# Attention mask marking: pre-scaled source-score rows staged per row group by the vector engine, with a handshake between vector and scalar engines

A Trainium2 kernel in raw Bass, reviewed for correctness before it was run.

## The reference

~~~python
import numpy as np
import jax
import jax.numpy as jnp
def _softmax(x, axis=-1):
    return jax.nn.softmax(x, axis=axis)
def _gelu(x):
    return jax.nn.gelu(x, approximate=True)
def _silu(x):
    return jax.nn.silu(x)
def _sigmoid(x):
    return jax.nn.sigmoid(x)
def _layernorm(x, axis=-1, eps=1e-05):
    m = jnp.mean(x, axis=axis, keepdims=True)
    v = jnp.var(x, axis=axis, keepdims=True)
    return (x - m) / jnp.sqrt(v + eps)
def _scatter_add(tgt, idx, src, axis=0):
    return tgt.at[idx].add(src)
def _segment_sum(src, seg, n):
    return jax.ops.segment_sum(src, seg, n)
kernel_name = 'mk_adj_seq_d1_adj_r2_f25e41'
def setup_inputs(seed: int=0):
    np.random.seed(seed)
    _w = jnp.asarray
    def _rec_inputs():
        import jax
        import jax.numpy as jnp
        _gk = jax.random.key(seed)
        x = -0.0005207 + 1.001 * jax.random.normal(jax.random.fold_in(_gk, 1), (8192, 256), jnp.float32)
        _w = (1.0 + jnp.arange(8192, dtype=jnp.float32)) ** (-0.5)
        _w = _w / _w.mean()
        _pij = jnp.clip(0.000244141 * _w[:, None] * _w[None, :], 0.0, 1.0)
        _a = jax.random.uniform(jax.random.fold_in(_gk, 2), (8192, 8192)) < _pij
        adj = _a.astype(jnp.int32)
        return (x, adj)
    x, adj = _rec_inputs()
    def _L0_gnn_setup():
        import jax, jax.numpy as jnp
        import numpy as np
        N, DIM = (2048, 256)
        F_OUT = DIM // 8
        HID = int(DIM * 2.0)
        ALPHA = 0.2
        MASK_VAL = -9000000000000000.0
        def _layernorm(x, g, b, eps=1e-05):
            mu = x.mean(-1, keepdims=True)
            var = ((x - mu) ** 2).mean(-1, keepdims=True)
            return (x - mu) * jax.lax.rsqrt(var + eps) * g + b
        key = jax.random.key(seed)
        ks = jax.random.split(key, 8)
        x = jax.random.normal(ks[0], (N, DIM), jnp.float32)
        adj = jax.random.randint(ks[1], (N, N), 0, 2, jnp.int32)
        W = jax.random.normal(ks[2], (DIM, F_OUT), jnp.float32) * 0.1
        a = jax.random.normal(ks[3], (2 * F_OUT, 1), jnp.float32) * 0.1
        fc_w = jax.random.normal(ks[4], (DIM, F_OUT), jnp.float32) * 0.1
        fc_b = jnp.zeros((DIM,), jnp.float32)
        ln1_g = jnp.ones((DIM,), jnp.float32)
        ln1_b = jnp.zeros((DIM,), jnp.float32)
        ln2_g = jnp.ones((DIM,), jnp.float32)
        ln2_b = jnp.zeros((DIM,), jnp.float32)
        fc1_w = jax.random.normal(ks[5], (HID, DIM), jnp.float32) * 0.05
        fc1_b = jnp.zeros((HID,), jnp.float32)
        fc2_w = jax.random.normal(ks[6], (DIM, HID), jnp.float32) * 0.05
        fc2_b = jnp.zeros((DIM,), jnp.float32)
        return dict(x=x, adj=adj, W=W, a=a, fc_w=fc_w, fc_b=fc_b, ln1_g=ln1_g, ln1_b=ln1_b, ln2_g=ln2_g, ln2_b=ln2_b, fc1_w=fc1_w, fc1_b=fc1_b, fc2_w=fc2_w, fc2_b=fc2_b)
    _L0_gnn_all = _L0_gnn_setup()
    _L0_gnn_in = {k: v for k, v in _L0_gnn_all.items() if k in ('W', 'a', 'fc_w', 'fc_b', 'ln1_g', 'ln1_b', 'ln2_g', 'ln2_b', 'fc1_w', 'fc1_b', 'fc2_w', 'fc2_b')}
    del _L0_gnn_all
    return {'x': x, 'adj': adj, 'L0_gnn_W': _L0_gnn_in['W'], 'L0_gnn_a': _L0_gnn_in['a'], 'L0_gnn_fc_w': _L0_gnn_in['fc_w'], 'L0_gnn_fc_b': _L0_gnn_in['fc_b'], 'L0_gnn_ln1_g': _L0_gnn_in['ln1_g'], 'L0_gnn_ln1_b': _L0_gnn_in['ln1_b'], 'L0_gnn_ln2_g': _L0_gnn_in['ln2_g'], 'L0_gnn_ln2_b': _L0_gnn_in['ln2_b'], 'L0_gnn_fc1_w': _L0_gnn_in['fc1_w'], 'L0_gnn_fc1_b': _L0_gnn_in['fc1_b'], 'L0_gnn_fc2_w': _L0_gnn_in['fc2_w'], 'L0_gnn_fc2_b': _L0_gnn_in['fc2_b']}
def reference(x, adj, L0_gnn_W, L0_gnn_a, L0_gnn_fc_w, L0_gnn_fc_b, L0_gnn_ln1_g, L0_gnn_ln1_b, L0_gnn_ln2_g, L0_gnn_ln2_b, L0_gnn_fc1_w, L0_gnn_fc1_b, L0_gnn_fc2_w, L0_gnn_fc2_b):
    import jax
    import jax.numpy as jnp
    def _L0_gnn_ref(x, adj, W, a, fc_w, fc_b, ln1_g, ln1_b, ln2_g, ln2_b, fc1_w, fc1_b, fc2_w, fc2_b):
        import jax, jax.numpy as jnp
        import numpy as np
        N, DIM = (2048, 256)
        F_OUT = DIM // 8
        HID = int(DIM * 2.0)
        ALPHA = 0.2
        MASK_VAL = -9000000000000000.0
        def _layernorm(x, g, b, eps=1e-05):
            mu = x.mean(-1, keepdims=True)
            var = ((x - mu) ** 2).mean(-1, keepdims=True)
            return (x - mu) * jax.lax.rsqrt(var + eps) * g + b
        h = _layernorm(x, ln1_g, ln1_b)
        Wh = h @ W
        f_src = Wh @ a[:F_OUT, 0]
        f_dst = Wh @ a[F_OUT:, 0]
        e = f_src[:, None] + f_dst[None, :]
        e = jnp.where(e >= 0, e, ALPHA * e)
        att = jax.nn.softmax(jnp.where(adj > 0, e, MASK_VAL), axis=1)
        h_prime = att @ Wh
        attn_out = h_prime @ fc_w.T + fc_b
        x = x + attn_out
        h2 = _layernorm(x, ln2_g, ln2_b)
        m = jax.nn.gelu(h2 @ fc1_w.T + fc1_b, approximate=False)
        m = m @ fc2_w.T + fc2_b
        return x + m
    x = _L0_gnn_ref(x, adj, L0_gnn_W, L0_gnn_a, L0_gnn_fc_w, L0_gnn_fc_b, L0_gnn_ln1_g, L0_gnn_ln1_b, L0_gnn_ln2_g, L0_gnn_ln2_b, L0_gnn_fc1_w, L0_gnn_fc1_b, L0_gnn_fc2_w, L0_gnn_fc2_b)
    return x
_drawn_inputs = setup_inputs
def setup_inputs(seed=0):
    import zlib
    import numpy as np
    out = dict(_drawn_inputs(seed))
    spreads = {'L0_gnn_fc_b': (0.0, 0.1),
     'L0_gnn_ln1_g': (1.0, 0.2),
     'L0_gnn_ln1_b': (0.0, 0.1),
     'L0_gnn_ln2_g': (1.0, 0.2),
     'L0_gnn_ln2_b': (0.0, 0.1),
     'L0_gnn_fc1_b': (0.0, 0.1),
     'L0_gnn_fc2_b': (0.0, 0.1)}
    factors = {}
    for name, (base, spread) in spreads.items():
        noise = np.random.default_rng([zlib.crc32(name.encode()), seed]).standard_normal(out[name].shape)
        drawn = base * np.exp(spread * noise) if base else spread * noise
        out[name] = jnp.asarray(drawn.astype(out[name].dtype))
    for name, factor in factors.items():
        out[name] = (out[name] * factor).astype(out[name].dtype)
    return out
~~~

## The kernel before

This version passed the check below.

~~~python
from contextlib import ExitStack
import concourse.bass as bass
from concourse import mybir
F32 = mybir.dt.float32
BF16 = mybir.dt.bfloat16
ALU = mybir.AluOpType
ACT = mybir.ActivationFunctionType
AX_X = mybir.AxisListType.X
RMAX = bass.bass_isa.ReduceOp.max
P = 128
ALPHA = 0.2
EPS = 1e-5
PARTS = 3
STEEP = 2.0 ** 40
def build_gat(nc, x, adj, w, w_t, a_pair, fc_t, fc_b, ln1_gb, ln2_gb, fc1_t, fc1_b, fc2_t, fc2_b, out):
    N, DIM = x.shape
    F = w.shape[1]
    FO = F + 1
    HID = fc1_t.shape[1]
    KC = DIM // P
    HC = HID // P
    JB = N // P
    ROWS = 512
    RB = ROWS // P
    GROUPS = N // ROWS
    UNIT = 4
    UNITS = JB // UNIT
    CHUNKS = UNITS // 2
    CCOLS = N // CHUNKS
    RING = 4
    AHEAD = RING - 1
    W3 = PARTS * FO
    CONSTS = 6
    CONSTS_ALL = CONSTS + PARTS + 2
    NODE_STEPS = 7
    ATT_STEPS = 8
    BAT = 16
    x_v = x.rearrange("(n p) d -> p n d", p=P)
    adj_v = adj.rearrange("(n p) j -> p n j", p=P)
    out_v = out.rearrange("(n p) d -> p n d", p=P)
    with ExitStack() as ctx:
        def sb(name, shape, dt=F32):
            return ctx.enter_context(nc.sbuf_tensor(name, shape, dt))
        def pb(name, shape, dt=F32):
            return ctx.enter_context(nc.psum_tensor(name, shape, dt))
        def sem(name):
            return ctx.enter_context(nc.semaphore(name))
        w_aug = sb("w_aug", [P, KC, F + 2])
        w_src = sb("w_src", [P, KC, P])
        w_tr = sb("w_tr", [F, DIM])
        a_sd = sb("a_sd", [F, 2])
        fc_sb = sb("fc_sb", [F, DIM])
        fcb_row = sb("fcb_row", [P, DIM])
        fc2b_row = sb("fc2b_row", [P, DIM])
        ln1 = sb("ln1", [P, 2, KC])
        ln2 = sb("ln2", [P, 2, KC])
        fc1_sb = sb("fc1_sb", [P, KC, HID])
        fc1b = sb("fc1b", [P, HC])
        fc2_sb = sb("fc2_sb", [P, HC, DIM])
        ident = sb("ident", [P, P])
        identb = sb("identb", [P, P], BF16)
        ones_n = sb("ones_n", [P, P])
        fold3 = sb("fold3", [W3, FO])
        minus_half = sb("minus_half", [P, RB])
        eps = sb("eps", [P, RB])
        scratch = sb("scratch", [P, 1])
        wh = sb("wh", [P, JB, FO])
        sd = sb("sd", [P, 2, JB])
        s_rows = sb("s_rows", [P, N])
        steep_d = sb("steep_d", [P, JB])
        edge = sb("edge", [P, 2])
        edge_all = sb("edge_all", [P, 2])
        neg_d = sb("neg_d", [P, JB])
        d_shift = sb("d_shift", [P, JB])
        s_top = sb("s_top", [P, JB])
        s_guard = sb("s_guard", [P, JB])
        row_args = sb("row_args", [P, 2, JB])
        row_scale = sb("row_scale", [P, 2, JB])
        col_scale = sb("col_scale", [P, 2, JB])
        wh_sum = sb("wh_sum", [P, F])
        mean_row = sb("mean_row", [P, F])
        vals = [sb(f"vals{k}", [P, JB, W3], BF16) for k in range(2)]
        cut = [sb(f"cut{k}", [P, BAT, FO]) for k in range(2)]
        masks = [sb(f"masks{k}", [P, RB, CCOLS], BF16) for k in range(RING)]
        above = [sb(f"above{k}", [P, UNIT, ROWS], BF16) for k in range(2)]
        pos = [sb(f"pos{k}", [P, UNIT, ROWS], BF16) for k in range(2)]
        neg = [sb(f"neg{k}", [P, UNIT, ROWS], BF16) for k in range(2)]
        sums = sb("sums", [W3, 2, ROWS])
        scaled = [sb(f"scaled{k}", [P, RB, FO]) for k in range(2)]
        total = sb("total", [P, RB, FO])
        lonely = sb("lonely", [P, RB])
        lonely_mean = sb("lonely_mean", [P, RB, F])
        denom = sb("denom", [P, RB])
        inv_denom = sb("inv_denom", [P, RB])
        numer = sb("numer", [P, RB, F])
        att = sb("att", [P, RB, F])
        att_t = sb("att_t", [F, ROWS])
        x_in = [sb(f"x_in{k}", [P, RB, DIM]) for k in range(2)]
        x_fcb = x_in[1]
        x_mid = sb("x_mid", [P, RB, DIM])
        x_fc2b = sb("x_fc2b", [P, RB, DIM])
        h_n = sb("h_n", [P, RB, DIM])
        h_t = sb("h_t", [P, KC, ROWS])
        act_t = sb("act_t", [P, HC, ROWS])
        y_out = sb("y_out", [P, RB, DIM])
        stats = [sb(f"stats{k}", [P, RB, 6]) for k in range(2)]
        mean_var = [sb(f"mean_var{k}", [P, RB, 2]) for k in range(2)]
        var_eps = sb("var_eps", [P, RB])
        rstd = [sb(f"rstd{k}", [P, RB]) for k in range(2)]
        flipped = [pb(f"flipped{k}", [P, UNIT, ROWS], BF16) for k in range(2)]
        acc = [pb(f"acc{k}", [P, ROWS]) for k in range(2)]
        tail = [pb(f"tail{k}", [P, ROWS]) for k in range(2)]
        w_landed = sem("w_landed")
        gb_landed = sem("gb_landed")
        tail_w_landed = sem("tail_w_landed")
        x_landed = [sem(f"x_landed{k}") for k in range(2)]
        consts = sem("consts")
        wa_ready = sem("wa_ready")
        wa_saved = sem("wa_saved")
        stat_step = sem("stat_step")
        stats_done = sem("stats_done")
        rstd_step = sem("rstd_step")
        rstd_done = sem("rstd_done")
        normed = sem("normed")
        h_flipped = sem("h_flipped")
        h_t_done = sem("h_t_done")
        projected = sem("projected")
        s_saved = sem("s_saved")
        wh_saved = sem("wh_saved")
        node_step = sem("node_step")
        edges_local = sem("edges_local")
        edges_done = sem("edges_done")
        scales_ready = sem("scales_ready")
        wh_summed = sem("wh_summed")
        mean_ready = sem("mean_ready")
        mean_saved = sem("mean_saved")
        cut_step = sem("cut_step")
        vals_ready = sem("vals_ready")
        adj_landed = [sem(f"adj_landed{k}") for k in range(RING)]
        mask_ready = sem("mask_ready")
        chunk_flipped = sem("chunk_flipped")
        unit_flipped = sem("unit_flipped")
        above_ready = sem("above_ready")
        pos_ready = sem("pos_ready")
        neg_ready = sem("neg_ready")
        unit_added = sem("unit_added")
        sums_saved = sem("sums_saved")
        folded = sem("folded")
        att_step = sem("att_step")
        att_flipped = sem("att_flipped")
        att_t_ready = sem("att_t_ready")
        proj_ready = sem("proj_ready")
        x_fcb_ready = sem("x_fcb_ready")
        x_mid_ready = sem("x_mid_ready")
        stats2_step = sem("stats2_step")
        stats2_done = sem("stats2_done")
        rstd2_step = sem("rstd2_step")
        rstd2_done = sem("rstd2_done")
        x_fc2b_ready = sem("x_fc2b_ready")
        normed2 = sem("normed2")
        h2_flipped = sem("h2_flipped")
        h2_t_done = sem("h2_t_done")
        fc1_ready = sem("fc1_ready")
        gelu_done = sem("gelu_done")
        fc2_ready = sem("fc2_ready")
        y_ready = sem("y_ready")
        y_stored = sem("y_stored")
        x2_landed = sem("x2_landed")
        def over_groups(eng, body):
            body(0, first=True)
            with eng.Fori(1, GROUPS - 1) as g:
                body(g)
            body(GROUPS - 1, last=True)
        def over_pairs(eng, body):
            body(0, first=True)
            with eng.Fori(1, GROUPS // 2 - 1) as i:
                body(i)
            body(GROUPS // 2 - 1, last=True)
        block = ctx.enter_context(nc.Block())
        @block.sync
        def _(sp):
            def load_x(k, n):
                return sp.dma_start(x_in[k][:], x_v[:, bass.ds(n * RB, RB), :])
            load_x(0, 0).then_inc(x_landed[0], 16)
            sp.dma_start(w_aug[:, :, 0:F], w.rearrange("(c p) f -> p c f", p=P)).then_inc(w_landed, 16)
            sp.dma_start(w_tr[:], w_t).then_inc(w_landed, 16)
            sp.dma_start(a_sd[:], a_pair).then_inc(w_landed, 16)
            load_x(1, 1).then_inc(x_landed[1], 16)
            sp.dma_start(ln1[:], ln1_gb).then_inc(gb_landed, 16)
            sp.dma_start(ln2[:], ln2_gb).then_inc(gb_landed, 16)
            sp.dma_start(fc1b[:], fc1_b).then_inc(gb_landed, 16)
            sp.dma_start(fc_sb[:], fc_t).then_inc(tail_w_landed, 16)
            sp.dma_start(fc1_sb[:], fc1_t.rearrange("(c p) h -> p c h", p=P)).then_inc(tail_w_landed, 16)
            sp.dma_start(fc2_sb[:], fc2_t.rearrange("(c p) d -> p c d", p=P)).then_inc(tail_w_landed, 16)
            sp.dma_start(fcb_row[:], fc_b.to_broadcast([P, DIM])).then_inc(tail_w_landed, 16)
            sp.dma_start(fc2b_row[:], fc2_b.to_broadcast([P, DIM])).then_inc(tail_w_landed, 16)
            with sp.Fori(1, GROUPS // 2) as i:
                for k in range(2):
                    sp.wait_ge(normed, i * 2 + k - 1)
                    load_x(k, i * 2 + k).then_inc(x_landed[k], 16)
            def store(q, part):
                half = RB // 2
                sp.wait_ge(y_ready, q * 2 + part + 1)
                sp.dma_start(out_v[:, bass.ds(q * RB + part * half, half), :],
                             y_out[:, part * half:(part + 1) * half, :]).then_inc(y_stored, 16)
            def finish(q):
                sp.wait_ge(x_fcb_ready, q)
                load_x(0, q).then_inc(x2_landed, 16)
                store(q, 0)
                store(q, 1)
            sp.wait_ge(normed, GROUPS)
            with sp.Fori(0, GROUPS) as q:
                finish(q)
            sp.wait_ge(y_stored, 16 * 2 * GROUPS)
        @block.gpsimd
        def _(pool):
            def load_chunk(g, c):
                pool.dma_start(masks[c % RING][:], adj_v[:, bass.ds(g * RB, RB), c * CCOLS:(c + 1) * CCOLS])\
                    .then_inc(adj_landed[c % RING], 16)
            for c in range(AHEAD):
                load_chunk(0, c)
            nc.gpsimd.memset(ident[:], 0.0).then_inc(consts, 1)
            nc.gpsimd.memset(fold3[:], 0.0).then_inc(consts, 1)
            nc.gpsimd.memset(minus_half[:], -0.5).then_inc(consts, 1)
            nc.gpsimd.memset(eps[:], EPS).then_inc(consts, 1)
            nc.gpsimd.memset(wh[:], 1.0).then_inc(consts, 1)
            nc.gpsimd.memset(ones_n[:], 1.0 / N).then_inc(consts, 1)
            pool.wait_ge(consts, CONSTS)
            nc.gpsimd.affine_select(out=ident[:], in_=ident[:], compare_op=ALU.not_equal, fill=1.0,
                                    base=0, pattern=[[-1, P]], channel_multiplier=1).then_inc(consts, 1)
            for part in range(PARTS):
                nc.gpsimd.affine_select(out=fold3[:], in_=fold3[:], compare_op=ALU.not_equal, fill=1.0,
                                        base=-part * FO, pattern=[[-1, FO]], channel_multiplier=1)\
                    .then_inc(consts, 1)
                pool.wait_ge(consts, CONSTS + 2 + part)
            nc.gpsimd.tensor_copy(identb[:], ident[:]).then_inc(consts, 1)
            def inverse_deviation(step, base, mv, to, done):
                nc.gpsimd.tensor_tensor(var_eps[:], mv[:, :, 1], eps[:], ALU.add).then_inc(step, 1)
                pool.wait_ge(step, base + 1)
                nc.gpsimd.tensor_tensor(to[:], var_eps[:], minus_half[:], ALU.pow).then_inc(done, 1)
                pool.wait_ge(done, base + 1)
            with pool.Fori(0, GROUPS // 2) as i:
                for k in range(2):
                    pool.wait_ge(stats_done, i * 2 + k + 1)
                    inverse_deviation(rstd_step, i * 2 + k, mean_var[k], rstd[k], rstd_done)
            pool.wait_ge(edges_local, 2)
            nc.gpsimd.partition_all_reduce(edge_all[:], edge[:], P, RMAX).then_inc(edges_done, 1)
            pool.wait_ge(tail_w_landed, 5 * 16)
            def body(g, first=False, last=False):
                q = g - 1
                for c in range(CHUNKS):
                    if not (last and c + AHEAD >= CHUNKS):
                        if not (first and c == 0):
                            pool.wait_ge(chunk_flipped, g * CHUNKS + c)
                        ahead = c + AHEAD
                        load_chunk(g + ahead // CHUNKS, ahead % CHUNKS)
                    if not first:
                        finish_rows(q, c)
            def finish_rows(q, c):
                if c == 0:
                    pool.wait_ge(x2_landed, 16 * (q + 1))
                    pool.wait_ge(x_mid_ready, q)
                    nc.gpsimd.tensor_tensor(x_fcb[:], x_in[0][:],
                                            fcb_row[:].unsqueeze(1).to_broadcast([P, RB, DIM]),
                                            ALU.add).then_inc(x_fcb_ready, 1)
                if c == 2:
                    pool.wait_ge(stats2_done, q + 1)
                    inverse_deviation(rstd2_step, q, mean_var[0], rstd[0], rstd2_done)
                    pool.wait_ge(x_mid_ready, q + 1)
                    nc.gpsimd.tensor_tensor(x_fc2b[:], x_mid[:],
                                            fc2b_row[:].unsqueeze(1).to_broadcast([P, RB, DIM]),
                                            ALU.add).then_inc(x_fc2b_ready, 1)
            over_groups(pool, body)
            for c in range(CHUNKS):
                finish_rows(GROUPS - 1, c)
        def affine_flip(act, gb, ready):
            for c in range(KC):
                last = nc.scalar.activation(h_t[:, c, :], tail[c][:], ACT.Identity,
                                            bias=gb[:, 1, c:c + 1], scale=gb[:, 0, c:c + 1])
            last.then_inc(ready, 1)
        @block.scalar
        def _(act):
            act.wait_ge(gb_landed, 3 * 16)
            act.wait_ge(wa_ready, 1)
            for c in range(KC):
                nc.scalar.activation(w_aug[:, c, F:F + 2], tail[0][:, 2 * c:2 * c + 2], ACT.Copy)
                last = nc.scalar.activation(w_src[:, c, :], tail[1][:, c * P:(c + 1) * P], ACT.Copy)
            last.then_inc(wa_saved, 1)
            with act.Fori(0, GROUPS) as t:
                act.wait_ge(h_flipped, t + 1)
                affine_flip(act, ln1, h_t_done)
                act.wait_ge(projected, t + 1)
                nc.scalar.activation(s_rows[:, bass.ds(t * ROWS, ROWS)], acc[1][:], ACT.Copy)\
                    .then_inc(s_saved, 1)
            act.wait_ge(node_step, NODE_STEPS)
            nc.scalar.activation(col_scale[:, 0, :], d_shift[:], ACT.Exp)
            nc.scalar.activation(col_scale[:, 1, :], d_shift[:], ACT.Exp, scale=ALPHA)
            nc.scalar.activation(row_scale[:], row_args[:], ACT.Exp).then_inc(scales_ready, 1)
            def mark(g, u, U):
                for j in range(UNIT):
                    jb = u * UNIT + j
                    last = nc.scalar.activation(above[u % 2][:, j, :], s_rows[:, bass.ds(g * ROWS, ROWS)],
                                                ACT.Relu, bias=steep_d[:, jb:jb + 1], scale=STEEP)
                last.then_inc(above_ready, 1)
            def finish_rows(q, u):
                if u == 0:
                    act.wait_ge(unit_added, (q + 1) * UNITS)
                    act.wait_ge(folded, q)
                    for k in range(2):
                        last = nc.scalar.activation(sums[:, k, :], acc[k][0:W3, :], ACT.Copy)
                    last.then_inc(sums_saved, 1)
                if u == 3:
                    act.wait_ge(att_flipped, q + 1)
                    nc.scalar.activation(att_t[:], tail[1][0:F, :], ACT.Copy).then_inc(att_t_ready, 1)
                if u == 7:
                    act.wait_ge(h2_flipped, q + 1)
                    affine_flip(act, ln2, h2_t_done)
                if 8 <= u < 8 + HC:
                    m = u - 8
                    act.wait_ge(fc1_ready, q * HC + m + 1)
                    nc.scalar.activation(act_t[:, m, :], tail[m % 2][:], ACT.Gelu,
                                         bias=fc1b[:, m:m + 1]).then_inc(gelu_done, 1)
            def body(g, first=False, last=False):
                for u in range(UNITS):
                    if not (last and u == UNITS - 1):
                        free = g * UNITS + u if isinstance(g, int) else act.snap(g * UNITS + u)
                        act.wait_ge(node_step, NODE_STEPS)
                        if not (first and u == 0):
                            act.wait_ge(pos_ready, free)
                        nxt = u + 1
                        mark(g + nxt // UNITS, nxt % UNITS, None)
                    if not first:
                        finish_rows(g - 1, u)
            mark(0, 0, None)
            over_groups(act, body)
            for u in range(UNITS):
                finish_rows(GROUPS - 1, u)
        @block.tensor
        def _(pe):
            pe.wait_ge(w_landed, 3 * 16)
            for c in range(KC):
                nc.tensor.matmul(tail[0][:, 2 * c:2 * c + 2], w_tr[:, c * P:(c + 1) * P], a_sd[:],
                                 start=True, stop=True)
                last = nc.tensor.matmul(tail[1][:, c * P:(c + 1) * P], w_tr[:, c * P:(c + 1) * P],
                                        a_sd[:, 0:1].to_broadcast([F, P]), start=True, stop=True)
            last.then_inc(wa_ready, 1)
            pe.wait_ge(consts, CONSTS_ALL)
            pe.wait_ge(wa_saved, 1)
            def flip_rows(done):
                for c in range(KC):
                    for r in range(RB):
                        last = nc.tensor.transpose(tail[c][:, r * P:(r + 1) * P],
                                                   h_n[:, r, c * P:(c + 1) * P], ident[:])
                last.then_inc(done, 1)
            with pe.Fori(0, GROUPS) as t:
                pe.wait_ge(normed, t + 1)
                pe.wait_ge(h_t_done, t)
                flip_rows(h_flipped)
                pe.wait_ge(h_t_done, t + 1)
                pe.wait_ge(wh_saved, t)
                pe.wait_ge(s_saved, t)
                for r in range(RB):
                    for c in range(KC):
                        nc.tensor.matmul(acc[0][:, r * (F + 2):(r + 1) * (F + 2)],
                                         h_t[:, c, r * P:(r + 1) * P], w_aug[:, c, :],
                                         start=(c == 0), stop=(c == KC - 1))
                for c in range(KC):
                    last = nc.tensor.matmul(acc[1][:], w_src[:, c, :], h_t[:, c, :],
                                            start=(c == 0), stop=(c == KC - 1))
                last.then_inc(projected, 1)
            pe.wait_ge(wh_summed, 1)
            pe.wait_ge(h_t_done, GROUPS)
            nc.tensor.matmul(tail[0][:, 0:F], ones_n[:], wh_sum[:], start=True, stop=True).then_inc(mean_ready, 1)
            pe.wait_ge(mean_saved, 1)
            def flip(g, u):
                c = u // 2
                if u % 2 == 0:
                    pe.wait_ge(mask_ready, g * CHUNKS + c + 1)
                for j in range(UNIT):
                    col = (u % 2 * UNIT + j) * P
                    for r in range(RB):
                        last = nc.tensor.transpose(flipped[u % 2][:, j, r * P:(r + 1) * P],
                                                   masks[c % RING][:, r, col:col + P], identb[:])
                last.then_inc(unit_flipped, 1)
                if u % 2:
                    pe.wait_ge(unit_flipped, g * UNITS + u + 1)
                    pe.sem_inc(chunk_flipped, 1)
            def add(g, u):
                for k, side, ready in ((0, pos, pos_ready), (1, neg, neg_ready)):
                    pe.wait_ge(ready, g * UNITS + u + 1)
                    for j in range(UNIT):
                        jb = u * UNIT + j
                        last = nc.tensor.matmul(acc[k][0:W3, :], vals[k][:, jb, :], side[u % 2][:, j, :],
                                                start=(jb == 0), stop=(jb == JB - 1))
                last.then_inc(unit_added, 1)
            def finish_rows(q, u):
                if u == 1:
                    pe.wait_ge(sums_saved, q + 1)
                    pe.wait_ge(y_ready, 2 * q)
                    for r in range(RB):
                        for k in range(2):
                            last = nc.tensor.matmul(tail[0][:, (2 * r + k) * FO:(2 * r + k + 1) * FO],
                                                    sums[:, k, r * P:(r + 1) * P], fold3[:],
                                                    start=True, stop=True)
                    last.then_inc(folded, 1)
                if u == 3:
                    pe.wait_ge(att_step, (q + 1) * ATT_STEPS)
                    for r in range(RB):
                        last = nc.tensor.transpose(tail[1][0:F, r * P:(r + 1) * P], att[:, r, :], ident[:])
                    last.then_inc(att_flipped, 1)
                if u == 4:
                    pe.wait_ge(att_t_ready, q + 1)
                    for r in range(RB):
                        last = nc.tensor.matmul(tail[r // 2][:, r % 2 * DIM:(r % 2 + 1) * DIM],
                                                att_t[:, r * P:(r + 1) * P], fc_sb[:], start=True, stop=True)
                    last.then_inc(proj_ready, 1)
                if u == 7:
                    pe.wait_ge(normed2, q + 1)
                    flip_rows(h2_flipped)
                if 8 <= u < 8 + HC:
                    m = u - 8
                    pe.wait_ge(h2_t_done, q + 1)
                    if m >= 2:
                        pe.wait_ge(gelu_done, q * HC + m - 1)
                    for c in range(KC):
                        last = nc.tensor.matmul(tail[m % 2][:], fc1_sb[:, c, m * P:(m + 1) * P], h_t[:, c, :],
                                                start=(c == 0), stop=(c == KC - 1))
                    last.then_inc(fc1_ready, 1)
                if 12 <= u < 15:
                    pe.wait_ge(gelu_done, (q + 1) * HC)
                    for r in ((0,), (1,), (2, 3))[u - 12]:
                        for m in range(HC):
                            last = nc.tensor.matmul(tail[r // 2][:, r % 2 * DIM:(r % 2 + 1) * DIM],
                                                    act_t[:, m, r * P:(r + 1) * P], fc2_sb[:, m, :],
                                                    start=(m == 0), stop=(m == HC - 1))
                    if u > 12:
                        last.then_inc(fc2_ready, 1)
            def body(g, first=False, last=False):
                for u in range(UNITS):
                    if not (first and u < 2):
                        pe.wait_ge(neg_ready, g * UNITS + u - 1)
                    flip(g, u)
                    if u > 0:
                        if u == 1 and not first:
                            pe.wait_ge(sums_saved, g)
                        if first and (u - 1) % (BAT // UNIT) == 0:
                            pe.wait_ge(vals_ready, (u - 1) // (BAT // UNIT) + 1)
                        add(g, u - 1)
                    elif not first:
                        add(g - 1, UNITS - 1)
                    if not first:
                        finish_rows(g - 1, u)
            over_groups(pe, body)
            add(GROUPS - 1, UNITS - 1)
            pe.wait_ge(tail_w_landed, 5 * 16)
            for u in range(UNITS):
                finish_rows(GROUPS - 1, u)
        @block.vector
        def _(dve):
            def row_stats(xt, st, mv, step, base, done):
                for r in range(RB):
                    last = nc.vector.bn_stats(st[:, r, :], xt[:, r, :])
                last.then_inc(step, 1)
                dve.wait_ge(step, base + 1)
                nc.vector.memset(scratch[:], 0.0)
                for r in range(RB):
                    last = nc.vector.bn_aggr(mv[:, r, :], st[:, r, :])
                last.then_inc(done, 1)
            def normalise(xt, mv, rs, done):
                for r in range(RB):
                    last = nc.vector.tensor_scalar(h_n[:, r, :], xt[:, r, :], mv[:, r, 0:1], rs[:, r:r + 1],
                                                   ALU.subtract, ALU.mult)
                last.then_inc(done, 1)
            def stats_of(i, k):
                dve.wait_ge(x_landed[k], i * 16 + 16)
                row_stats(x_in[k], stats[k], mean_var[k], stat_step, i * 2 + k, stats_done)
            def save_nodes(t):
                dve.wait_ge(projected, t + 1)
                got = acc[0][:, 0:RB * (F + 2)].rearrange("p (r f) -> p r f", r=RB)
                nc.vector.tensor_copy(wh[:, bass.ds(t * RB, RB), 0:F], got[:, :, 0:F])
                nc.vector.tensor_copy(sd[:, :, bass.ds(t * RB, RB)],
                                      got[:, :, F:F + 2].rearrange("p r k -> p k r")).then_inc(wh_saved, 1)
            def pair(i, first=False, last=False):
                for k in range(2):
                    t = i * 2 + k
                    if not (last and k):
                        stats_of(i + k, 1 - k)
                    dve.wait_ge(rstd_done, t + 1)
                    dve.wait_ge(stats_done, t + 1)
                    if not (first and k == 0):
                        dve.wait_ge(h_flipped, t)
                    normalise(x_in[k], mean_var[k], rstd[k], normed)
                    if not (first and k == 0):
                        save_nodes(t - 1)
            dve.wait_ge(consts, CONSTS_ALL)
            stats_of(0, 0)
            over_pairs(dve, pair)
            save_nodes(GROUPS - 1)
            steps = [0]
            def node(ins):
                steps[0] += 1
                ins.then_inc(node_step, 1)
                dve.wait_ge(node_step, steps[0])
            dve.wait_ge(wh_saved, GROUPS)
            nc.vector.reduce_max(edge[:, 0:1], sd[:, 1, :], AX_X).then_inc(edges_local, 1)
            node(nc.vector.tensor_scalar(neg_d[:], sd[:, 1, :], -1.0, None, ALU.mult))
            nc.vector.reduce_max(edge[:, 1:2], neg_d[:], AX_X).then_inc(edges_local, 1)
            nc.vector.reduce_sum(wh_sum[:], wh[:, :, 0:F].rearrange("p n f -> p f n"), AX_X).then_inc(wh_summed, 1)
            node(nc.vector.tensor_scalar(steep_d[:], sd[:, 1, :], STEEP, None, ALU.mult))
            dve.wait_ge(edges_done, 1)
            node(nc.vector.tensor_scalar(d_shift[:], sd[:, 1, :], edge_all[:, 0:1], None, ALU.subtract))
            node(nc.vector.tensor_scalar(s_top[:], sd[:, 0, :], edge_all[:, 0:1], None, ALU.add))
            node(nc.vector.scalar_tensor_tensor(out=s_guard[:], in0=s_top[:], scalar=ALPHA, in1=s_top[:],
                                                op0=ALU.mult, op1=ALU.max))
            node(nc.vector.tensor_tensor(row_args[:, 0, :], s_top[:], s_guard[:], ALU.subtract))
            node(nc.vector.scalar_tensor_tensor(out=row_args[:, 1, :], in0=s_top[:], scalar=ALPHA,
                                                in1=s_guard[:], op0=ALU.mult, op1=ALU.subtract))
            assert steps[0] == NODE_STEPS
            dve.wait_ge(mean_ready, 1)
            nc.vector.tensor_copy(mean_row[:], tail[0][:, 0:F]).then_inc(mean_saved, 1)
            dve.wait_ge(scales_ready, 1)
            cuts = [0]
            def part(ins):
                cuts[0] += 1
                ins.then_inc(cut_step, 1)
                dve.wait_ge(cut_step, cuts[0])
            def cut_values(b):
                at = slice(b * BAT, (b + 1) * BAT)
                for k in range(2):
                    hi, mid, lo = (vals[k][:, at, n * FO:(n + 1) * FO] for n in range(PARTS))
                    part(nc.vector.tensor_tensor(cut[0][:], wh[:, at, :],
                                                 col_scale[:, k, at].unsqueeze(2).to_broadcast([P, BAT, FO]),
                                                 ALU.mult))
                    part(nc.vector.tensor_copy(hi, cut[0][:]))
                    part(nc.vector.tensor_tensor(cut[1][:], cut[0][:], hi, ALU.subtract))
                    part(nc.vector.tensor_copy(mid, cut[1][:]))
                    last = nc.vector.tensor_tensor(lo, cut[1][:], mid, ALU.subtract)
                    if k == 0:
                        part(last)
                    else:
                        last.then_inc(vals_ready, 1)
                        dve.wait_ge(vals_ready, b + 1)
            for b in range(JB // BAT):
                cut_values(b)
            def clean(g, c):
                dve.wait_ge(adj_landed[c % RING], (g * (CHUNKS // RING) + c // RING + 1) * 16)
                m = masks[c % RING]
                nc.vector.tensor_scalar(m[:], m[:], 0.0, 1.0, ALU.max, ALU.min).then_inc(mask_ready, 1)
            def finish_rows(q, u):
                if u == 2:
                    dve.wait_ge(folded, q + 1)
                    got = tail[0][:, 0:RB * 2 * FO].rearrange("p (r k f) -> p r k f", r=RB, k=2)
                    n = [0]
                    def step(ins):
                        n[0] += 1
                        ins.then_inc(att_step, 1)
                        dve.wait_ge(att_step, q * ATT_STEPS + n[0])
                    for k in range(2):
                        step(nc.vector.tensor_tensor(
                            scaled[k][:], got[:, :, k, :],
                            row_scale[:, k, bass.ds(q * RB, RB)].unsqueeze(2).to_broadcast([P, RB, FO]),
                            ALU.mult))
                    step(nc.vector.tensor_tensor(total[:], scaled[0][:], scaled[1][:], ALU.add))
                    step(nc.vector.tensor_scalar(lonely[:], total[:, :, F], 0.0, None, ALU.is_equal))
                    nc.vector.tensor_tensor(lonely_mean[:], lonely[:].unsqueeze(2).to_broadcast([P, RB, F]),
                                            mean_row[:].unsqueeze(1).to_broadcast([P, RB, F]), ALU.mult)
                    step(nc.vector.tensor_tensor(denom[:], total[:, :, F], lonely[:], ALU.add))
                    step(nc.vector.reciprocal(inv_denom[:], denom[:]))
                    step(nc.vector.tensor_tensor(numer[:], total[:, :, 0:F], lonely_mean[:], ALU.add))
                    step(nc.vector.tensor_tensor(att[:], numer[:],
                                                 inv_denom[:].unsqueeze(2).to_broadcast([P, RB, F]), ALU.mult))
                    assert n[0] == ATT_STEPS
                if u == 5:
                    dve.wait_ge(proj_ready, q + 1)
                    dve.wait_ge(x_fcb_ready, q + 1)
                    dve.wait_ge(x_fc2b_ready, q)
                    for k in range(2):
                        rows = slice(k * RB // 2, (k + 1) * RB // 2)
                        last = nc.vector.tensor_tensor(x_mid[:, rows, :],
                                                       tail[k][:].rearrange("p (r d) -> p r d", d=DIM),
                                                       x_fcb[:, rows, :], ALU.add)
                    last.then_inc(x_mid_ready, 1)
                    dve.wait_ge(x_mid_ready, q + 1)
                    row_stats(x_mid, stats[0], mean_var[0], stats2_step, q, stats2_done)
                if u == 7:
                    dve.wait_ge(rstd2_done, q + 1)
                    dve.wait_ge(stats2_done, q + 1)
                    normalise(x_mid, mean_var[0], rstd[0], normed2)
                if u in (14, 15):
                    k = u - 14
                    rows = slice(k * RB // 2, (k + 1) * RB // 2)
                    dve.wait_ge(fc2_ready, q * 2 + k + 1)
                    dve.wait_ge(x_fc2b_ready, q + 1)
                    dve.wait_ge(y_stored, q * 32)
                    nc.vector.tensor_tensor(y_out[:, rows, :], tail[k][:].rearrange("p (r d) -> p r d", d=DIM),
                                            x_fc2b[:, rows, :], ALU.add).then_inc(y_ready, 1)
            def body(g, first=False, last=False):
                for u in range(UNITS):
                    if u % 2 == 0 and not (last and u == UNITS - 2):
                        c = u // 2 + 1
                        clean(g + c // CHUNKS, c % CHUNKS)
                    if not first:
                        finish_rows(g - 1, u)
                    U = g * UNITS + u
                    dve.wait_ge(unit_flipped, U + 1)
                    dve.wait_ge(above_ready, U + 1)
                    if not (first and u < 2):
                        dve.wait_ge(unit_added, U - 1)
                    nc.vector.tensor_tensor(pos[u % 2][:], above[u % 2][:], flipped[u % 2][:], ALU.min)\
                        .then_inc(pos_ready, 1)
                    dve.wait_ge(pos_ready, U + 1)
                    nc.vector.tensor_tensor(neg[u % 2][:], flipped[u % 2][:], pos[u % 2][:], ALU.subtract)\
                        .then_inc(neg_ready, 1)
            clean(0, 0)
            over_groups(dve, body)
            for u in range(UNITS):
                finish_rows(GROUPS - 1, u)
def kernel(x, adj, L0_gnn_W, L0_gnn_a, L0_gnn_fc_w, L0_gnn_fc_b, L0_gnn_ln1_g, L0_gnn_ln1_b,
           L0_gnn_ln2_g, L0_gnn_ln2_b, L0_gnn_fc1_w, L0_gnn_fc1_b, L0_gnn_fc2_w, L0_gnn_fc2_b):
    import numpy as np
    import concourse.bacc as bacc
    from concourse.bass_utils import run_bass_kernel_spmd
    def columns(v):
        return np.asarray(v).reshape(-1, P).T
    laid = {
        "x": np.asarray(x),
        "adj": np.asarray(adj),
        "w": np.asarray(L0_gnn_W),
        "w_t": np.asarray(L0_gnn_W).T,
        "a_pair": np.asarray(L0_gnn_a).reshape(2, -1).T,
        "fc_t": np.asarray(L0_gnn_fc_w).T,
        "fc_b": np.asarray(L0_gnn_fc_b)[None, :],
        "ln1_gb": np.stack([columns(L0_gnn_ln1_g), columns(L0_gnn_ln1_b)], axis=1),
        "ln2_gb": np.stack([columns(L0_gnn_ln2_g), columns(L0_gnn_ln2_b)], axis=1),
        "fc1_t": np.asarray(L0_gnn_fc1_w).T,
        "fc1_b": columns(L0_gnn_fc1_b),
        "fc2_t": np.asarray(L0_gnn_fc2_w).T,
        "fc2_b": np.asarray(L0_gnn_fc2_b)[None, :],
    }
    nc = bacc.Bacc("TRN2", target_bir_lowering=False, num_devices=1)
    arrays, args = {}, []
    for name, v in laid.items():
        arrays[f"in_{name}"] = np.ascontiguousarray(v)
        args.append(nc.dram_tensor(f"in_{name}", v.shape, mybir.dt.from_np(v.dtype), kind="ExternalInput").ap())
    out = nc.dram_tensor("out", laid["x"].shape, F32, kind="ExternalOutput").ap()
    build_gat(nc, *args, out)
    r = run_bass_kernel_spmd(nc, [arrays], core_ids=[0])
    return r.results[0]["out"]
~~~

## The change

The scalar engine marks which pairs have a positive score by a steep Relu over the current 512 columns of `s_rows`. The change has the vector engine copy those columns once per group into a fixed buffer, `s_now`, already multiplied by `STEEP`. Each of the 64 activations of a group then reads a static address and needs no scale. A semaphore, `rows_taken`, tells the scalar engine that the next group's rows are in place, and `above_ready` tells the vector engine when the buffer may be overwritten. The repeated `node_step` waits and the snapped register in the scalar loop are dropped.

~~~diff
--- before.py
+++ after.py
@@ -66,8 +66,9 @@
         scratch = sb("scratch", [P, 1])
         wh = sb("wh", [P, JB, FO])
         sd = sb("sd", [P, 2, JB])
         s_rows = sb("s_rows", [P, N])
+        s_now = sb("s_now", [P, ROWS])
         steep_d = sb("steep_d", [P, JB])
         edge = sb("edge", [P, 2])
         edge_all = sb("edge_all", [P, 2])
         neg_d = sb("neg_d", [P, JB])
@@ -139,8 +140,9 @@
         adj_landed = [sem(f"adj_landed{k}") for k in range(RING)]
         mask_ready = sem("mask_ready")
         chunk_flipped = sem("chunk_flipped")
         unit_flipped = sem("unit_flipped")
+        rows_taken = sem("rows_taken")
         above_ready = sem("above_ready")
         pos_ready = sem("pos_ready")
         neg_ready = sem("neg_ready")
         unit_added = sem("unit_added")
@@ -295,13 +297,13 @@
             act.wait_ge(node_step, NODE_STEPS)
             nc.scalar.activation(col_scale[:, 0, :], d_shift[:], ACT.Exp)
             nc.scalar.activation(col_scale[:, 1, :], d_shift[:], ACT.Exp, scale=ALPHA)
             nc.scalar.activation(row_scale[:], row_args[:], ACT.Exp).then_inc(scales_ready, 1)
-            def mark(g, u, U):
+            def mark(g, u):
                 for j in range(UNIT):
                     jb = u * UNIT + j
-                    last = nc.scalar.activation(above[u % 2][:, j, :], s_rows[:, bass.ds(g * ROWS, ROWS)],
-                                                ACT.Relu, bias=steep_d[:, jb:jb + 1], scale=STEEP)
+                    last = nc.scalar.activation(above[u % 2][:, j, :], s_now[:],
+                                                ACT.Relu, bias=steep_d[:, jb:jb + 1])
                 last.then_inc(above_ready, 1)
             def finish_rows(q, u):
                 if u == 0:
                     act.wait_ge(unit_added, (q + 1) * UNITS)
@@ -322,17 +324,18 @@
                                          bias=fc1b[:, m:m + 1]).then_inc(gelu_done, 1)
             def body(g, first=False, last=False):
                 for u in range(UNITS):
                     if not (last and u == UNITS - 1):
-                        free = g * UNITS + u if isinstance(g, int) else act.snap(g * UNITS + u)
-                        act.wait_ge(node_step, NODE_STEPS)
+                        if u == UNITS - 1:
+                            act.wait_ge(rows_taken, g + 2)
                         if not (first and u == 0):
-                            act.wait_ge(pos_ready, free)
+                            act.wait_ge(pos_ready, g * UNITS + u)
                         nxt = u + 1
-                        mark(g + nxt // UNITS, nxt % UNITS, None)
+                        mark(g + nxt // UNITS, nxt % UNITS)
                     if not first:
                         finish_rows(g - 1, u)
-            mark(0, 0, None)
+            act.wait_ge(rows_taken, 1)
+            mark(0, 0)
             over_groups(act, body)
             for u in range(UNITS):
                 finish_rows(GROUPS - 1, u)
         @block.tensor
@@ -545,8 +548,11 @@
             def clean(g, c):
                 dve.wait_ge(adj_landed[c % RING], (g * (CHUNKS // RING) + c // RING + 1) * 16)
                 m = masks[c % RING]
                 nc.vector.tensor_scalar(m[:], m[:], 0.0, 1.0, ALU.max, ALU.min).then_inc(mask_ready, 1)
+            def take_rows(g):
+                nc.vector.tensor_scalar(s_now[:], s_rows[:, bass.ds(g * ROWS, ROWS)], STEEP, None, ALU.mult)\
+                    .then_inc(rows_taken, 1)
             def finish_rows(q, u):
                 if u == 2:
                     dve.wait_ge(folded, q + 1)
                     got = tail[0][:, 0:RB * 2 * FO].rearrange("p (r k f) -> p r k f", r=RB, k=2)
@@ -598,8 +604,11 @@
                 for u in range(UNITS):
                     if u % 2 == 0 and not (last and u == UNITS - 2):
                         c = u // 2 + 1
                         clean(g + c // CHUNKS, c % CHUNKS)
+                    if u == UNITS - 1 and not last:
+                        dve.wait_ge(above_ready, (g + 1) * UNITS)
+                        take_rows(g + 1)
                     if not first:
                         finish_rows(g - 1, u)
                     U = g * UNITS + u
                     dve.wait_ge(unit_flipped, U + 1)
@@ -611,8 +620,10 @@
                     dve.wait_ge(pos_ready, U + 1)
                     nc.vector.tensor_tensor(neg[u % 2][:], flipped[u % 2][:], pos[u % 2][:], ALU.subtract)\
                         .then_inc(neg_ready, 1)
             clean(0, 0)
+            dve.wait_ge(s_saved, GROUPS)
+            take_rows(0)
             over_groups(dve, body)
             for u in range(UNITS):
                 finish_rows(GROUPS - 1, u)
 def kernel(x, adj, L0_gnn_W, L0_gnn_a, L0_gnn_fc_w, L0_gnn_fc_b, L0_gnn_ln1_g, L0_gnn_ln1_b,
~~~

## The check

The check is the build for the chip, then a run in the instruction-level simulator with its race detector on. The run must end, and the outputs must be finite and agree with the reference within bounds. The ways it can end:

A. it passes
B. a data race: two accesses to the same memory (SBUF, PSUM or DRAM) that nothing orders, a PSUM bank conflict among them
C. a semaphore race: a wait that different increments can meet, or an increment or clear that is not ordered with a wait and can change what the wait sees
D. deadlock or hang: instructions wait on each other for ever, whether the build finds the cycle, the simulator stops, or the run times out
E. NaN or inf turns up in an output or on the way
F. wrong values: finite, but they differ from the reference by more than the check allows
G. a read of memory that was never written or still holds another tile's data, or an access out of bounds
H. the build refuses the kernel: no space, an operand or instruction that the hardware rules do not allow, or a check of the builder such as low-precision accumulation
I. the chip stops the program with an error

## The review, before the run

Sizes used: N = 8192, ROWS = 512, GROUPS = 16, UNITS = 16, UNIT = 4, JB = 64.

**`s_now`, read after write.** DVE writes it in `take_rows`, and ACT reads it in `mark`.
- `take_rows(0)` raises `rows_taken` to 1, and ACT has `act.wait_ge(rows_taken, 1)` before `mark(0, 0)`.
- `take_rows(g + 1)` raises it to g+2. ACT waits `rows_taken, g + 2` at u = 15, just before `mark(g+1, 0)`.
- Marks 1..15 of that group follow in ACT program order.
- DVE makes 16 increments: one initial and one for each g = 0..14. The last body skips both the take and the wait.

**`s_now`, write after read.** This single buffer is the place that deserves the least trust.
- DVE waits `above_ready, (g + 1) * UNITS` before overwriting.
- `mark(0,0)` gives count 1, and ACT's step u of body g adds the mark of unit g·16+u+1.
- The count is therefore (g+1)·16 exactly when `mark(g, 15)` has completed at ACT's u = 14.
- The next mark is held by `rows_taken`, so no mark of the next group can meet the count early.
- The increment sits on the last of four activations on an in-order engine, as before.

**Deadlock.** At u = 15 DVE now waits for `mark(g,15)` before `finish_rows(g-1, 15)`.
- `mark(g,15)` needs `pos_ready >= g*16+14`, which is units through 13. DVE has already issued unit 14.
- ACT's earlier tail work (u = 0, 3, 7, 8..11) depends on `unit_added`, `folded`, `att_flipped`, `h2_flipped` and `fc1_ready`. All of these are fed by steps before DVE's u = 15.
- PE needs the second half of `y_ready` only at u = 1 of the next group.
- DVE already waited for this same `above_ready` value later in the unit, so no cycle appears.
- At start, DVE reaches `take_rows(0)` after `scales_ready`, which ACT signals before it waits on `rows_taken`. The intervening `clean(0, 0)` waits only on a DMA.

**`above` double buffer.** Unit V reuses the slot of V-2. ACT waits `pos_ready, g * UNITS + u` before marking unit g·16+u+1, so unit g·16+u-1 has been read. This is the same value as before, without the snap. The other engines pass such loop expressions straight to `wait_ge`.

**`s_rows`.** ACT writes it, and DVE now reads it. `dve.wait_ge(s_saved, GROUPS)` covers all 16 writes, since `s_saved` rises once per trip. The largest slice is 15·512 to 8192, in bounds. DVE already uses register offsets in `save_nodes` and on `row_scale`.

**`steep_d`.** The wait removed from the loop was redundant. ACT passes `act.wait_ge(node_step, NODE_STEPS)` before its exponentials. There are exactly seven `node` calls, and `steep_d` is the second and is never rewritten.

**Semaphores.** `rows_taken` has one producer, and so do `above_ready` and `s_saved`. About 61 semaphores are in use, under the 256 on the core, of which some are reserved.

**Space.** `s_now` adds 2 KiB per partition. The sum of all SBUF tensors is about 195,300 bytes. The Trainium skill's SBUF page gives roughly 208 KiB usable, so it fits. PSUM is untouched.

**Numerics.** STEEP is 2^40, so the product into fp32 `s_now` is exact. The old form was fma(s, 2^40, d·2^40). The new one adds the same two exact terms with one rounding, so results are identical. The ScalarE page describes the affine step as one fused, singly rounded operation. The default scale of 1 is already relied on by the Gelu call with only a bias. No overflow arises at these magnitudes.

**Operands.** The new `tensor_scalar` is fp32 SBUF to SBUF with one immediate, the same form as the one producing `steep_d`. All of `s_now` is written before any read.

Chances: A 94%, B 2%, C 0.5%, D 1%, E 0.2%, F 0.8%, G 0.5%, H 0.9%, I 0.1%.

Forecast: A

## The result

The version passed the check.

## An earlier try

An earlier version of this change failed with a data race:

~~~text
RaceCondition: Single-core race (core 0)
WRITE(s_now) without proper synchronization with prior op READ(s_now) which is Activation instruction #120, but this WRITE is only synchronized with Activation instructions through #112.
Prior Instruction I-431 : ACT Activation out=[dt.bfloat16@above1_set+1536:[[2048, 128], [1, 512]]] in=[dt.float32@s_now_set:[[512, 128], [1, 512]], dt.float32@steep_d_set+63:[[64, 128], [1, 1]], 1099511627776, 0] func=ActivationFunctionType.Relu  update:S[above_ready]++1
Current Instruction I-432 : ACT Activation out=[dt.float32@s_now_set:[[512, 128], [1, 512]]] in=[dt.float32@s_rows_set+512:[[8192, 128], [1, 512]], 0, 1, 0] func=ActivationFunctionType.Copy  update:S[rows_taken]++1
~~~

From that version to this one:

~~~diff
--- before.py
+++ after.py
@@ -298,14 +298,11 @@
             nc.scalar.activation(col_scale[:, 0, :], d_shift[:], ACT.Exp)
             nc.scalar.activation(col_scale[:, 1, :], d_shift[:], ACT.Exp, scale=ALPHA)
             nc.scalar.activation(row_scale[:], row_args[:], ACT.Exp).then_inc(scales_ready, 1)
-            def take_rows(g):
-                nc.scalar.activation(s_now[:], s_rows[:, bass.ds(g * ROWS, ROWS)], ACT.Copy)\
-                    .then_inc(rows_taken, 1)
             def mark(g, u):
                 for j in range(UNIT):
                     jb = u * UNIT + j
                     last = nc.scalar.activation(above[u % 2][:, j, :], s_now[:],
-                                                ACT.Relu, bias=steep_d[:, jb:jb + 1], scale=STEEP)
+                                                ACT.Relu, bias=steep_d[:, jb:jb + 1])
                 last.then_inc(above_ready, 1)
             def finish_rows(q, u):
                 if u == 0:
@@ -329,7 +326,6 @@
                 for u in range(UNITS):
                     if not (last and u == UNITS - 1):
                         if u == UNITS - 1:
-                            take_rows(g + 1)
                             act.wait_ge(rows_taken, g + 2)
                         if not (first and u == 0):
                             act.wait_ge(pos_ready, g * UNITS + u)
@@ -337,8 +333,6 @@
                         mark(g + nxt // UNITS, nxt % UNITS)
                     if not first:
                         finish_rows(g - 1, u)
-            act.wait_ge(s_saved, GROUPS)
-            take_rows(0)
             act.wait_ge(rows_taken, 1)
             mark(0, 0)
             over_groups(act, body)
@@ -555,6 +549,9 @@
                 dve.wait_ge(adj_landed[c % RING], (g * (CHUNKS // RING) + c // RING + 1) * 16)
                 m = masks[c % RING]
                 nc.vector.tensor_scalar(m[:], m[:], 0.0, 1.0, ALU.max, ALU.min).then_inc(mask_ready, 1)
+            def take_rows(g):
+                nc.vector.tensor_scalar(s_now[:], s_rows[:, bass.ds(g * ROWS, ROWS)], STEEP, None, ALU.mult)\
+                    .then_inc(rows_taken, 1)
             def finish_rows(q, u):
                 if u == 2:
                     dve.wait_ge(folded, q + 1)
@@ -608,6 +605,9 @@
                     if u % 2 == 0 and not (last and u == UNITS - 2):
                         c = u // 2 + 1
                         clean(g + c // CHUNKS, c % CHUNKS)
+                    if u == UNITS - 1 and not last:
+                        dve.wait_ge(above_ready, (g + 1) * UNITS)
+                        take_rows(g + 1)
                     if not first:
                         finish_rows(g - 1, u)
                     U = g * UNITS + u
@@ -621,6 +621,8 @@
                     nc.vector.tensor_tensor(neg[u % 2][:], flipped[u % 2][:], pos[u % 2][:], ALU.subtract)\
                         .then_inc(neg_ready, 1)
             clean(0, 0)
+            dve.wait_ge(s_saved, GROUPS)
+            take_rows(0)
             over_groups(dve, body)
             for u in range(UNITS):
                 finish_rows(GROUPS - 1, u)
~~~

## Which parts matter

Each of these was run through the same check:

- the change without its part at lines 602 to 615 (from `if not first:`) of the kernel before: deadlocked ("DeadlockException: Deadlock detected! / simulate(): machine quiescent with 35 timeline(s) still parked — deadlock: /   core 0 I-113: parked on SemWait { wait: SyncWait { sync_type: semaphore, id: 158, ant_name: Some("y_ready"), wait_mode: sem_ge_reg, wait_value: None, wait_reg: Some("SP_tmp_110") }, receive_overhead_ns: 0 }")

## Why

The risky place is `s_now`, one buffer that is refilled once per group while the scalar engine reads it 64 times per group.

**Overwriting it, as the earlier try did.** There ACT refilled `s_now` itself with a Copy, with no wait that covered its last reads. The report says the write was ordered only through Activation #112, while the read was #120.

The numbers count out:
- 4 setup activations, 16 × 3 in the node loop, 3 exponentials and the first Copy make 56.
- Marks 0 to 15 of group 0 add 64, so the last read of unit 15 is #120. Its bias at `steep_d_set+63` agrees.
- The last `pos_ready` wait that ACT had passed, at u = 14, asks for 14. That covers marks 0 to 13, which is 56 + 56 = 112.

The eight unordered activations are the marks of units 14 and 15. ACT program order alone did not satisfy the detector.

**Overwriting it now.** DVE holds `dve.wait_ge(above_ready, (g + 1) * UNITS)` before `take_rows(g + 1)`. That count is met only when unit 15 of group g has been marked. ACT cannot supply it early from the next group, since `act.wait_ge(rows_taken, g + 2)` stands before `mark(g+1, 0)`.

Without this wait, DVE would be ordered only through unit 14, by its `above_ready, U + 1` at u = 14. Unit 15's four reads would then be exposed (not run).

**Reading it.** `rows_taken` rises 16 times: once before the groups and once in each body except the last. ACT waits for 1, then for 2 to 16.

In the run without the part at lines 602 to 615, both inserted `take_rows` calls fall away, because that span reaches from the loop to the lines after `clean(0, 0)`. By the code, ACT stands at `act.wait_ge(rows_taken, 1)` before `mark(0, 0)`. DVE's first unit needs `above_ready` at 1, which only that mark raises. DVE's `y_ready` increments come in later bodies, and SP waits for them in `store`. The message names SP on `y_ready`; the rest of the chain is read from the code.

**No cycle between the two waits.** At u = 15 DVE needs `mark(g, 15)`. ACT issues that at its u = 14, after `pos_ready` reaches 16g + 14, meaning units through 13. DVE raised those before it came to u = 15. With the take at DVE's u = 13, that mark would need unit 13's `pos`, which DVE issues only afterwards, and the two would stall (not run). A wait for `(g + 1) * UNITS + 1` would also stall, since the extra increment lies behind `rows_taken` (not run).

**Source rows.** `dve.wait_ge(s_saved, GROUPS)` covers all 16 writes of `s_rows`. DVE had already waited on `scales_ready`, which ACT raises after those writes, so the line may be redundant. No run shows which.

**Numerics.** `s_now` holds s · 2^40, exact in fp32 at these sizes, and the activation adds `steep_d` at scale 1. The sum is the same as with `scale=STEEP`. A leftover `scale=STEEP` would multiply the rows twice while the bias was multiplied once, and move the sign threshold (not run).

**Not settled.** The leave-out run shows that the two `take_rows` calls together are needed, not that the refills in the loop or the `above_ready` wait alone are. Only the earlier try bears on ordering, and there the writer was a different engine. The pass shows agreement within bounds, not identical bits.

## On a chip

The pass says nothing of speed. The Trainium skill's page on SBUF says that a VectorE `tensor_scalar` from SBUF to SBUF can take the port pair shared with GpSimd and hold up DMA descriptors generated there, so the new fp32 refills could delay the adjacency loads that `load_chunk` issues from that queue. Nothing shown tells whether ACT's unordered overwrite in the earlier try would give wrong data on a chip.

## The review in hindsight

The review was right, and it picked the right place: "This single buffer is the place that deserves the least trust." The deciding step was to count `above_ready` exactly: "(g+1)·16 exactly when `mark(g, 15)` has completed at ACT's u = 14", together with the remark that `rows_taken` keeps the next group's mark from meeting the count early. The earlier try failed on this very ordering, two marks short.

Its deadlock argument also held. It noted that DVE already waited for the same `above_ready` value later in the unit, so the new wait asks for that value sooner, ahead of `finish_rows`, and the old wait stays. The leave-out run fits its account of the handshake, since without the takes nothing raises `rows_taken`. No real flaw shows up against the runs.

## What to carry to other kernels

When a single buffer is refilled inside a loop, compute the exact semaphore count at the refill and check that it covers the last read of the old contents. In the earlier try a wait two units behind left eight reads exposed. Do not take program order on one engine as that proof: the detector refused a scalar-engine write after the scalar engine's own reads. When a handshake is added, also check that the producer runs for each wait of the consumer, before the loop as well as in its trips: leaving out both the first take and the refills deadlocked this kernel.
